# A change to a kernel

A Trainium2 kernel in Tile for eight cores. Each change is traced through the code before it is run; then its result is given, and at the end why.

## The inputs

From the reference program:

~~~python
kernel_name = 'mk_decoder_postln_d1_seqx_r4_97d4a1'
~~~

The reference program's inputs, by name, type and shape, before any split over the cores:

~~~text
x: bfloat16 [32, 128, 1024]
ctx_4096: bfloat16 [32, 128, 1024]
L0_attn_wq: bfloat16 [1024, 1024]
L0_attn_wk: bfloat16 [256, 1024]
L0_attn_wv: bfloat16 [256, 1024]
L0_attn_wo: bfloat16 [1024, 1024]
L0_xattn_weight: bfloat16 [128, 128, 3]
L0_ffn_A: bfloat16 [8, 16, 1024]
L0_ffn_B: bfloat16 [8, 1024, 16]
L0_ffn_Wr: bfloat16 [8, 1024]
L0_ffn_br: bfloat16 [8]
~~~

## The kernel

This version passes the check below.

~~~python
import math
import ml_dtypes
import numpy as np
from concourse import bass, mybir
from concourse.libnrt import PhysicalAddress, logical_to_physical_core_id
from concourse.kernels.custom_comms.operand import get_peer_info
B8 = ("core_a", "core_b", "hbm")
BF = mybir.dt.bfloat16
F32 = mybir.dt.float32
I32 = mybir.dt.int32
ACT = mybir.ActivationFunctionType
ALU = mybir.AluOpType
AX = mybir.AxisListType
ENG = mybir.EngineType
NB = 4
D = 1024
LN_EPS = 1e-5
COS_EPS = 1e-8
SCALE = 1.0 / math.sqrt(32.0)
HUGE = 3e38
SAFE = 1e18
G_BUFS = 14
def input_shard_spec():
    return {"x": (B8, None, None), "ctx_4096": (B8, None, None)}
def phys_of(logical):
    return PhysicalAddress.from_phys(logical_to_physical_core_id(logical))
def host_tables():
    ident = np.eye(128, dtype=np.float32)
    rot = np.zeros((128, 128), np.float32)
    for h in range(4):
        for d in range(16):
            rot[h * 32 + d, h * 32 + d + 16] = -1.0
            rot[h * 32 + d + 16, h * 32 + d] = 1.0
    up = np.arange(128)[None, :] >= np.arange(128)[:, None]
    mask_qk = np.where(up.T, HUGE, -HUGE).astype(np.float32)
    onehot = np.zeros((128, 64), np.float32)
    onehot[:, 31] = 1.0
    ones = np.ones((128, 128), np.float32)
    add_kq = np.where(up, 0.0, -1e30).astype(np.float32)
    bf = np.concatenate([ident, rot.T, rot, add_kq, mask_qk, ones, onehot], axis=1)
    inv = 1.0 / 10000.0 ** (np.arange(0, 32, 2, dtype=np.float32) / 32)
    fr = np.arange(128, dtype=np.float32)[:, None] * inv[None, :]
    emb = np.concatenate([fr, fr], axis=-1).T
    cs = np.concatenate([np.tile(np.cos(emb), (4, 1)), np.tile(np.sin(emb), (4, 1))], axis=1)
    return np.ascontiguousarray(bf.astype(ml_dtypes.bfloat16)), np.ascontiguousarray(cs.astype(np.float32))
def kernel(tc, ins, outs):
    nc = tc.nc
    x, ctx = ins["x"], ins["ctx_4096"]
    wq, wk, wv, wo = (ins["L0_attn_w" + s] for s in "qkvo")
    xw = ins["L0_xattn_weight"]
    fA, fB, fW, fb = (ins["L0_ffn_" + s] for s in ("A", "B", "Wr", "br"))
    out = outs[0]
    nc.scalar.preload_act_table_set("natural_log_exp_and_others")
    bf_np, cs_np = host_tables()
    bf_dram = nc.inline_tensor(bf_np, name="tab_bf")
    cs_dram = nc.inline_tensor(cs_np, name="tab_cs")
    with (
        tc.sbuf_pool(name="keep", bufs=1) as keep,
        tc.sbuf_pool(name="work", bufs=1) as work,
        tc.sbuf_pool(name="tiny", bufs=4) as tiny,
        tc.tile_pool(name="dram", bufs=1, space=bass.MemoryType.DRAM) as dram,
        tc.psum_pool(name="ps", bufs=1) as ps,
    ):
        replay = []
        def small(name):
            return ps.tile([128, 512], F32, tag="ol" if replay else "y", bufs=2 if replay else 4, name=name)
        def smallb(name):
            return ps.tile([128, 8, 128], BF, tag="y", bufs=4, name=name)
        def side(name, dtype=F32):
            return ps.tile([128, 512] if dtype == F32 else [128, 8, 128], dtype, tag="ol", bufs=2, name=name)
        def pair(name):
            t = ps.tile([128, 2, 512], F32, tag="sc", name=name)
            return [t[:, 0, :], t[:, 1, :]]
        gath = dram.tile([NB, 7, 128, D], BF, name="gath")
        wr16 = dram.tile([16, D], BF, name="wr16")
        rnd = dram.tile([NB * D + 1], F32, name="rnd")
        simd = dram.tile([2, NB * D + 4], BF, name="simd")
        x_sb = keep.tile([128, NB, D], BF, name="x_sb")
        xT = keep.tile([128, 8, 512], BF, name="xT")
        wkT = keep.tile([128, 8, 256], BF, name="wkT")
        wvT = keep.tile([128, 8, 256], BF, name="wvT")
        wqT = keep.tile([128, 8, 2, 4, 128], BF, name="wqT")
        woT = keep.tile([128, 2, 4, D], BF, name="woT")
        kT = keep.tile([128, 2, 2, 512], BF, name="kT")
        V = keep.tile([128, NB, 256], BF, name="V")
        t1 = keep.tile([128, 2, 4, 512], BF, name="t1")
        t2 = keep.tile([128, 2, 4, 512], BF, name="t2")
        attnT = keep.tile([128, 2, 4, 512], BF, name="attnT")
        S = keep.tile([128, 3, NB, D], BF, name="S")
        AT = keep.tile([128, 8, 144], BF, name="AT")
        Bt = keep.tile([128, 128, 8], BF, name="Bt")
        Wc = keep.tile([128, 3, 128], BF, name="Wc")
        brow = keep.tile([1, 8], BF, name="brow")
        tb = keep.tile([128, 832], BF, name="tb")
        cs = keep.tile([128, 256], F32, name="cs")
        epsln = keep.tile([128, 1], F32, name="epsln")
        minus_half = keep.tile([128, 1], F32, name="minus_half")
        acc = keep.tile([128, NB, 8], F32, name="acc")
        flag = keep.tile([1, 1], I32, name="flag")
        x1 = [keep.tile([128, D], BF, name=f"x1_{b}") for b in range(NB)]
        x2 = [keep.tile([128, D], BF, name=f"x2_{b}") for b in range(NB)]
        ot = [keep.tile([128, D], BF, name=f"ot_{b}") for b in range(NB)]
        loT = [keep.tile([128, 128], BF, name=f"loT_{b}") for b in range(NB)]
        ident, rotT, rot, add_kq, mask_qk, ones = (tb[:, i * 128:(i + 1) * 128] for i in range(6))
        onehot = tb[:, 768:832]
        cosb = cs[:, 0:128].unsqueeze(1).to_broadcast([128, 4, 128])
        sinb = cs[:, 128:256].unsqueeze(1).to_broadcast([128, 4, 128])
        def v4(ap):
            return ap.rearrange("p (b s) -> p b s", b=4)
        def bsl(b):
            return slice(b * 128, (b + 1) * 128)
        junk = keep.tile([128, 512], BF, name="junk")
        nc.vector.memset(junk[:], 0.0)
        nc.sync.dma_start(out=tb[:, 0:128], in_=bf_dram[:, 0:128])
        for b in range(NB):
            nc.sync.dma_start(out=x_sb[:, b, :], in_=x[b, :, :])
        p = ps.tile([128, 512], F32, tag="ol", bufs=2, name="warm")
        for _ in range(9):
            nc.tensor.matmul(p[:], junk[:, 0:128], junk[:], start=True, stop=True)
        for c in range(2):
            nc.sync.dma_start_transpose(wkT[:, :, bsl(c)], wk[bsl(c), :])
        wq_parts = []
        def load_wq(c):
            for r in range(4):
                t = work.tile([128, D], BF, tag="g", bufs=G_BUFS, name="wqn")
                nc.sync.dma_start_transpose(t[:].rearrange("p (i o) -> p i o", i=8), wq[bsl(c * 4 + r), :])
                wq_parts.append(t)
        nc.sync.dma_start(out=cs[:], in_=cs_dram[:, :])
        nc.sync.dma_start(out=tb[:, 128:832], in_=bf_dram[:, 128:832])
        load_wq(0)
        for c in range(2):
            nc.sync.dma_start_transpose(wvT[:, :, bsl(c)], wv[bsl(c), :])
        e = [work.tile([128, D], BF, tag="g", bufs=G_BUFS, name=f"cx{b}") for b in range(NB)]
        for b in range(NB):
            nc.sync.dma_start(out=e[b][:], in_=ctx[b, :, :])
        load_wq(1)
        for t in range(8):
            nc.sync.dma_start_transpose(woT[:, :, :, bsl(t)].rearrange("p c r o -> p (c r) o"), wo[bsl(t), :])
        xwn = work.tile([128, 128, 3], BF, name="xwn")
        nc.sync.dma_start(out=xwn[:], in_=xw[:, :, :])
        nc.sync.dma_start(out=brow[:], in_=fb[:].unsqueeze(0))
        for i in range(2):
            nc.sync.dma_start(out=wr16[i * 8:(i + 1) * 8, :], in_=fW[:, :])
        bn = work.tile([128, 8, 8, 16], BF, name="bn")
        nc.sync.dma_start(out=bn[:].rearrange("p h o r -> p h (o r)"),
                          in_=fB[:, :, :].rearrange("h (p o) r -> p h (o r)", o=8))
        nc.sync.dma_start_transpose(AT[:, :, 0:128], fA[:, :, :].rearrange("h r d -> (h r) d"))
        nc.sync.dma_start_transpose(AT[:, :, 128:144], wr16[:, :])
        nc.vector.memset(epsln[:], LN_EPS)
        nc.vector.memset(minus_half[:], -0.5)
        for b in range(NB):
            p = smallb("xp")
            for i in range(8):
                nc.tensor.transpose(p[:, i, :], x_sb[:, b, bsl(i)], ident)
            (nc.scalar.copy if b % 2 else nc.vector.tensor_copy)(xT[:, :, bsl(b)], p[:])
        kps = []
        for c in range(2):
            p = small("kp")
            for i in range(8):
                nc.tensor.matmul(p[:], wkT[:, i, bsl(c)], xT[:, i, :], start=(i == 0), stop=(i == 7))
            kc = work.tile([128, 512], BF, tag="kc", bufs=2, name="kc")
            ks = work.tile([128, 512], BF, tag="ks", bufs=2, name="ks")
            nc.vector.tensor_mul(v4(kc[:]), v4(p[:]), cosb)
            nc.vector.tensor_mul(v4(ks[:]), v4(p[:]), sinb)
            kps.append((kc, ks))
        for c in range(2):
            kc, ks = kps[c]
            p1, p2 = small("k1"), small("k2")
            nc.tensor.matmul(p1[:], ident, kc[:], start=True, stop=False)
            nc.tensor.matmul(p1[:], rotT, ks[:], start=False, stop=True)
            nc.scalar.copy(kT[:, 0, c, :], p1[:])
            nc.tensor.matmul(p2[:], rot, kc[:], start=True, stop=False)
            nc.tensor.matmul(p2[:], ident, ks[:], start=False, stop=True)
            nc.scalar.copy(kT[:, 1, c, :], p2[:])
        def v_proj(b):
            p = small("vp")
            for i in range(8):
                nc.tensor.matmul(p[:, 0:256], xT[:, i, bsl(b)], wvT[:, i, :], start=(i == 0), stop=(i == 7))
            nc.scalar.copy(V[:, b, :], p[:, 0:256])
        def keep_warm(n):
            p = ps.tile([128, 512], F32, tag="ol", bufs=2, name="warm")
            for _ in range(n):
                nc.tensor.matmul(p[:], junk[:, 0:128], junk[:], start=True, stop=True)
        def q_proj(c, g):
            p = small("qp")
            for i in range(8):
                nc.tensor.matmul(p[:], wqT[:, i, c, g, :], xT[:, i, :], start=(i == 0), stop=(i == 7))
            nc.vector.tensor_mul(v4(t1[:, c, g, :]), v4(p[:]), cosb)
            nc.vector.tensor_mul(v4(t2[:, c, g, :]), v4(p[:]), sinb)
        def q_perm(c):
            for r in range(4):
                nc.vector.tensor_copy(wqT[:, :, c, :, r * 32:(r + 1) * 32],
                                      wq_parts[c * 4 + r][:].rearrange("p (i g d) -> p i g d", i=8, g=4))
        q_perm(0)
        for g in range(4):
            q_proj(0, g)
        probs = {}
        def att_scores(c, b, h):
            sc = ps.tile([128, 2, 512], F32, tag="sc", name="sc")
            on_pe = c == 1
            if on_pe:
                for j in range(2):
                    nc.tensor.matmul(sc[:, j, :].rearrange("p (g q) -> p g q", g=4), ident,
                                     add_kq.unsqueeze(1).to_broadcast([128, 4, 128]), start=True, stop=False)
            for v, t in ((0, t1), (1, t2)):
                for j in range(2):
                    r = h * 2 + j
                    rs = slice(r * 32, (r + 1) * 32)
                    nc.tensor.matmul(sc[:, j, :].rearrange("p (g q) -> p g q", g=4),
                                     kT[rs, v, c, bsl(b)], t[rs, c, :, bsl(b)],
                                     start=(v == 0 and not on_pe), stop=(v == 1))
            P = work.tile([128, 2, 4, 128], BF, tag="P", bufs=4, name="P")
            Pv = P[:].rearrange("p r g q -> p (r g) q")
            nc.scalar.activation(P[:].rearrange("p r g q -> p r (g q)"), sc[:], ACT.Exp, scale=SCALE,
                                 accum_out=acc[:, b, c * 4 + h:c * 4 + h + 1])
            if not on_pe:
                nc.gpsimd.affine_select(out=Pv, in_=Pv, pattern=[[0, 8], [1, 128]], compare_op=ALU.is_ge,
                                        fill=0.0, base=0, channel_multiplier=-1)
            probs[c, b, h] = P
        def att_values(c, b, h):
            P = probs.pop((c, b, h))
            ol = ps.tile([128, 2, 2, 128], F32, tag="ol", bufs=2, name="ol")
            for u in (1, 0):
                for j in range(2):
                    hv = (c * 4 + h * 2 + j) * 32
                    lhs = ones[:, 0:32] if u else V[:, b, hv:hv + 32]
                    for g in range(4):
                        nc.tensor.matmul(ol[g * 32:(g + 1) * 32, u, j, :], lhs, P[:, j, g, :],
                                         start=True, stop=True)
            lr = work.tile([128, 2, 128], F32, tag="lr", bufs=2, name="lr")
            nc.scalar.activation(lr[:], ol[:, 1], ACT.Ln)
            rr = work.tile([128, 2, 128], F32, tag="rr", bufs=2, name="rr")
            nc.scalar.activation(rr[:], lr[:], ACT.Exp, scale=-1.0, accum_out=acc[:, b, c * 4 + 2 + h:c * 4 + 3 + h])
            nc.vector.tensor_mul(attnT[:, c, h * 2:h * 2 + 2, bsl(b)], ol[:, 0], rr[:])
        def attention_true_max(c, b):
            bs = bsl(b)
            ol = ps.tile([128, 2, 512], F32, tag="sc", name="olm")[:, 0, :]
            for r in range(4):
                rs = slice(r * 32, (r + 1) * 32)
                hv = (c * 4 + r) * 32
                s = side("sm")
                for g in range(4):
                    for v, t in ((0, t1), (1, t2)):
                        nc.tensor.matmul(s[:, bsl(g)], t[rs, c, g, bs], kT[rs, v, c, bs], start=(v == 0), stop=(v == 1))
                sm = work.tile([128, 4, 128], F32, tag="sm", name="sm")
                nc.vector.tensor_tensor(sm[:], v4(s[:]), mask_qk.unsqueeze(1).to_broadcast([128, 4, 128]), ALU.min)
                m = tiny.tile([128, 4], F32, tag="m", name="m")
                nc.vector.tensor_reduce(m[:], sm[:], axis=AX.X, op=ALU.max)
                nm = tiny.tile([128, 4], F32, tag="nmx", name="nmx")
                nc.vector.tensor_scalar(nm[:], m[:], -SCALE, None, ALU.mult)
                pm = work.tile([128, 4, 128], BF, tag="P", bufs=4, name="pm")
                z = tiny.tile([128, 4], F32, tag="zx", name="zx")
                for g in range(4):
                    nc.scalar.activation(pm[:, g, :], sm[:, g, :], ACT.Exp, bias=nm[:, g:g + 1], scale=SCALE,
                                         accum_out=z[:, g:g + 1])
                rz = tiny.tile([128, 4], F32, tag="rzx", name="rzx")
                nc.vector.reciprocal(rz[:], z[:])
                nc.vector.tensor_mul(pm[:], pm[:], rz[:].unsqueeze(2).to_broadcast([128, 4, 128]))
                pt = side("pt", BF)
                for g in range(4):
                    nc.tensor.transpose(pt[:, g, :], pm[:, g, :], ident)
                pts = work.tile([128, 512], BF, tag="ks", bufs=2, name="pts")
                nc.vector.tensor_copy(v4(pts[:]), pt[:, 0:4, :])
                for g in range(4):
                    nc.tensor.matmul(ol[g * 32:(g + 1) * 32, bsl(r)], V[:, b, hv:hv + 32], pts[:, bsl(g)],
                                     start=True, stop=True)
            nc.vector.tensor_copy(attnT[:, c, :, bs], v4(ol))
        live = {}
        def stats(key, h):
            d = live[key]
            if "st" not in d:
                d["st"] = tiny.tile([128, 2, 6], F32, tag="st", name="st")
            nc.vector.bn_stats(d["st"][:, h, :], d["y"][h][:])
        def norm_scale(key):
            d = live[key]
            mv = tiny.tile([128, 2], F32, tag="mv", name="mv")
            nc.vector.bn_aggr(mv[:], d["st"][:])
            lv = tiny.tile([128, 1], F32, tag="lv", name="lv")
            nc.gpsimd.tensor_add(lv[:], mv[:, 1:2], epsln[:])
            rs = tiny.tile([128, 1], F32, tag="rs", name="rs")
            nc.gpsimd.tensor_tensor(rs[:], lv[:], minus_half[:], ALU.pow)
            d["mv"], d["rs"] = mv, rs
        def norm_apply(key, dst):
            d = live.pop(key)
            mv, rs, y = d["mv"], d["rs"], d["y"]
            nb = tiny.tile([128, 1], F32, tag="nb", name="nb")
            nc.vector.tensor_scalar(nb[:], mv[:, 0:1], rs[:], -1.0, ALU.mult, ALU.mult)
            nc.vector.tensor_scalar(dst[:, 0:512], y[0][:], mv[:, 0:1], rs[:], ALU.subtract, ALU.mult)
            nc.scalar.activation(dst[:, 512:1024], y[1][:], ACT.Identity, bias=nb[:], scale=rs[:])
        def stage_a(b, step):
            key = ("A", b)
            if step in "xy":
                h = "xy".index(step)
                d = live.setdefault(key, {"y": []})
                if h == 1:
                    stats(key, 0)
                if len(d["y"]) == h:
                    d["y"].append(small("y1"))
                y = d["y"][h]
                hs = slice(h * 512, (h + 1) * 512)
                nc.tensor.matmul(y[:], ident, x_sb[:, b, hs], start=True, stop=False)
                for i in range(8):
                    nc.tensor.matmul(y[:], attnT[:, i // 4, i % 4, bsl(b)], woT[:, i // 4, i % 4, hs],
                                     start=False, stop=(i == 7))
            elif step == "m":
                stats(key, 1)
                norm_scale(key)
            else:
                norm_apply(key, x1[b])
        def stage_b(b, step):
            key = ("B", b)
            if step == "x":
                if key not in live:
                    y = [small("y2a"), small("y2b")]
                    g = [work.tile([128, D], BF, tag="g", bufs=G_BUFS, name=f"g{k}") for k in range(3)]
                    live[key] = {"y": y, "g": g}
                y, g = live[key]["y"], live[key]["g"]
                nc.vector.tensor_mul(g[1][:], x1[b][:], S[:, 1, b, :])
                for h in range(2):
                    hs = slice(h * 512, (h + 1) * 512)
                    nc.tensor.matmul(y[h][:], ident, x1[b][:, hs], start=True, stop=False)
                for h in range(2):
                    hs = slice(h * 512, (h + 1) * 512)
                    nc.tensor.matmul(y[h][:], Wc[:, 1, :], g[1][:, hs], start=False, stop=False)
                for k in (0, 2):
                    nc.vector.tensor_mul(g[k][:], x1[b][:], S[:, k, b, :])
            elif step == "y":
                y, g = live[key]["y"], live[key]["g"]
                for h in range(2):
                    a0 = 1 if h == 0 else 0
                    a1 = 512 if h == 0 else 511
                    nc.tensor.matmul(y[h][:, a0:512], Wc[:, 0, :], g[0][:, h * 512 + a0 - 1:h * 512 + 511],
                                     start=False, stop=False)
                    nc.tensor.matmul(y[h][:, 0:a1], Wc[:, 2, :], g[2][:, h * 512 + 1:h * 512 + 1 + a1],
                                     start=False, stop=True)
            elif step == "m":
                stats(key, 0)
                stats(key, 1)
                norm_scale(key)
            else:
                norm_apply(key, x2[b])
        def stage_c(b, step):
            key = ("C", b)
            if step == "x":
                p = side("x2p", BF)
                for i in range(8):
                    nc.tensor.transpose(p[:, i, :], x2[b][:, bsl(i)], ident)
                if key not in live:
                    live[key] = work.tile([128, D], BF, tag="g", bufs=G_BUFS, name="x2T")
                x2T = live[key]
                nc.vector.tensor_copy(x2T[:].rearrange("p (i s) -> p i s", i=8), p[:])
            elif step == "y":
                x2T = live[key]
                f = side("f1")
                for i in range(8):
                    nc.tensor.matmul(f[:, 0:136], x2T[:, bsl(i)], AT[:, i, 0:136], start=(i == 0), stop=False)
                nc.tensor.matmul(f[:, 128:136], ones[0:1, :], brow[:], start=False, stop=True)
                nm = tiny.tile([128, 1], F32, tag="nm", name="nm")
                nc.vector.tensor_reduce(nm[:], f[:, 128:136], axis=AX.X, op=ALU.max, negate=True)
                ex = tiny.tile([128, 8], F32, tag="ex", name="ex")
                z = tiny.tile([128, 1], F32, tag="z", name="z")
                nc.scalar.activation(ex[:], f[:, 128:136], ACT.Exp, bias=nm[:], accum_out=z[:])
                live[key] = f, ex, z
            else:
                f, ex, z = live.pop(key)
                rz = tiny.tile([128, 1], F32, tag="rz", name="rz")
                nc.vector.reciprocal(rz[:], z[:])
                sx = tiny.tile([128, 8], F32, tag="sx", name="sx")
                nc.vector.tensor_scalar(sx[:], ex[:], rz[:], 16.0, ALU.mult, ALU.mult)
                lo_ = work.tile([128, 8, 16], BF, tag="lo", bufs=2, name="lo")
                nc.vector.tensor_mul(lo_[:], f[:, 0:128].rearrange("p (h r) -> p h r", h=8),
                                     sx[:].unsqueeze(2).to_broadcast([128, 8, 16]))
                p = side("lop", BF)
                nc.tensor.transpose(p[:, 0, :], lo_[:].rearrange("p h r -> p (h r)"), ident)
                nc.vector.tensor_copy(loT[b][:], p[:, 0, :])
        def stage_e(b, step):
            key = ("E", b)
            if step == "x":
                if key not in live:
                    live[key] = {"y": [small("y3a"), small("y3b")] if b == NB - 1 else pair("y3")}
                y = live[key]["y"]
                for h in range(2):
                    hs = slice(h * 512, (h + 1) * 512)
                    nc.tensor.matmul(y[h][:], ident, x2[b][:, hs], start=True, stop=False)
                for h in range(2):
                    hs = slice(h * 512, (h + 1) * 512)
                    nc.tensor.matmul(y[h][:], loT[b][:], Bt[:].rearrange("p a b -> p (a b)")[:, hs],
                                     start=False, stop=True)
            elif step == "m":
                stats(key, 0)
                stats(key, 1)
                norm_scale(key)
            else:
                norm_apply(key, ot[b])
        def guard():
            lm = tiny.tile([128, 1], F32, tag="lm", name="lm")
            nc.vector.tensor_reduce(lm[:], acc[:], axis=AX.XY, op=ALU.max)
            bad = tiny.tile([128, 1], BF, tag="bad", name="bad")
            nc.vector.tensor_scalar(bad[:], lm[:], SAFE, None, ALU.is_gt)
            pf = ps.tile([128, 512], F32, tag="ol", bufs=2, name="pf")
            nc.tensor.matmul(pf[0:1, 0:1], ones[:, 0:1], bad[:], start=True, stop=True)
            nc.vector.tensor_copy(flag[:], pf[0:1, 0:1])
        prods = []
        def products(b):
            e2 = work.tile([128, D], BF, tag="g", bufs=G_BUFS, name="e2")
            ed = work.tile([128, D], BF, tag="g", bufs=G_BUFS, name="ed")
            prods.append((e2, ed))
            nc.scalar.activation(e2[:], e[b][:], ACT.Square)
            nc.vector.memset(ed[:, 0:1], 0.0)
            nc.vector.tensor_mul(ed[:, 1:D], e[b][:, 1:D], e[b][:, 0:D - 1])
        sims = {}
        def column_sums():
            pss = sims["pss"] = small("pss")
            for j in range(2):
                for q in range(8):
                    for b in range(NB):
                        nc.tensor.matmul(pss[b * 32:(b + 1) * 32, j * 128:(j + 1) * 128], onehot[:, 31 - q:63 - q],
                                         prods[b][j][:, bsl(q)], start=(q == 0 and j == 0), stop=(q == 7),
                                         skip_group_check=True)
        def similarities():
            pss = sims["pss"]
            ss = work.tile([128, 256], F32, name="ss")
            nc.vector.tensor_copy(ss[:], pss[:, 0:256])
            lg = work.tile([128, 128], F32, name="lg")
            nc.vector.tensor_scalar(lg[:], ss[:, 0:128], COS_EPS * COS_EPS, None, ALU.max)
            nc.scalar.activation(lg[:], lg[:], ACT.Ln)
            rn = work.tile([128, 128], F32, name="rn")
            nc.scalar.activation(rn[:], lg[:], ACT.Exp, scale=-0.5)
            rns = work.tile([128, 128], F32, name="rns")
            nc.gpsimd.memset(rns[:], 0.0)
            zz = work.tile([1, 2], F32, name="zz")
            nc.gpsimd.memset(zz[:], 0.0)
            zb = work.tile([1, 8], BF, name="zb")
            nc.gpsimd.memset(zb[:], 0.0)
            nc.sync.dma_start(out=rnd[0:1].unsqueeze(0), in_=zz[:, 0:1])
            nc.sync.dma_start(out=simd[:, 0:1].rearrange("j o -> o j"), in_=zb[:, 0:2])
            nc.sync.dma_start(out=simd[:, NB * D + 1:NB * D + 4].unsqueeze(0),
                              in_=zb[:, 0:6].rearrange("o (j f) -> o j f", j=2))
            def flat(t, off, b):
                return t[off + b * D:off + (b + 1) * D].rearrange("(q t) -> q t", t=128)
            for b in range(NB):
                nc.sync.dma_start(out=flat(rnd, 1, b), in_=rn[b * 32:b * 32 + 8, :])
            for b in range(NB):
                nc.sync.dma_start(out=rns[b * 32:b * 32 + 8, :], in_=flat(rnd, 0, b))
            sim = work.tile([128, 2, 128], BF, name="sim")
            tmp = work.tile([128, 2, 128], F32, name="tmp")
            nc.gpsimd.tensor_mul(tmp[:, 1, :], ss[:, 0:128], rn[:])
            nc.gpsimd.tensor_mul(sim[:, 1, :], tmp[:, 1, :], rn[:])
            nc.gpsimd.tensor_mul(tmp[:, 0, :], ss[:, 128:256], rn[:])
            nc.gpsimd.tensor_mul(sim[:, 0, :], tmp[:, 0, :], rns[:])
            for b in range(NB):
                nc.sync.dma_start(out=simd[:, 1 + b * D:1 + (b + 1) * D].rearrange("j (q t) -> q j t", t=128),
                                  in_=sim[b * 32:b * 32 + 8])
            for k in (1, 0, 2):
                lo = 0
                for j in range(3):
                    hi = next((c for c in range(128) if (3 * c + k) // 128 > j), 128)
                    off = 2 - k + (1 if j == 2 else 0)
                    src = simd[j % 2, off:off + NB * D]
                    nc.sync.dma_start(out=S[lo:hi, k, :, :].rearrange("p b f -> p (b f)"),
                                      in_=src.partition_broadcast(hi - lo))
                    lo = hi
        def small_weights():
            bn2 = work.tile([128, 8, 8, 16], BF, name="bn2")
            nc.vector.tensor_copy(bn2[:], bn[:].rearrange("p h o r -> p o h r"))
            p = smallb("bp")
            for i in range(8):
                nc.tensor.transpose(p[:, i, :], bn2[:, i].rearrange("p h r -> p (h r)"), ident)
            nc.scalar.copy(Bt[:].rearrange("p a b -> p b a"), p[:])
            p = smallb("xwp")
            for k in range(3):
                nc.tensor.transpose(p[:, k, :], xwn[:, :, k], ident)
            nc.scalar.copy(Wc[:], p[:, 0:3, :])
        done = []
        def run(text):
            for t in text.split():
                done.append(t)
                kind, n = t[0], int(t[1])
                if kind in "SP":
                    (att_scores if kind == "S" else att_values)(n, int(t[2]), "ab".index(t[3]))
                elif kind in "ABCE":
                    {"A": stage_a, "B": stage_b, "C": stage_c, "E": stage_e}[kind](n, t[2])
                elif kind == "Q":
                    q_proj(1, n)
                elif kind == "Y":
                    column_sums()
                elif kind == "G":
                    guard()
                elif kind == "T":
                    similarities()
                elif kind == "W":
                    small_weights()
                elif kind == "V":
                    v_proj(n)
                elif kind == "H":
                    tc.mark_branch_hint_location("row_max", "LikelyTaken")
                elif kind == "J":
                    keep_warm(n)
        q_perm(1)
        for b in range(NB):
            products(b)
        with tc.collective(replica_groups=[list(range(8))], shared_outs=[gath[:]], sems=4) as cc:
            def finish(b):
                for arm in tc.SwitchCoreId(engines=[ENG.Pool, ENG.SP], n=128):
                    r = arm.logical % 8
                    if r == 0:
                        if b == 0:
                            cc.wait_entry_barrier(synchronizes=[gath[:]])
                        ov = out[:, :, :].rearrange("(r b) p f -> b r p f", b=NB)
                        nc.sync.dma_start(out=ov[b, 0], in_=ot[b][:])
                        inc = 0
                        for q in range(1, 8):
                            peer = get_peer_info(phys_of(arm.logical + q), arm.pa)
                            inc += peer.peer_dma_mask.bit_count()
                        cc.wait_inc(cc.sems[b], inc, acquire=[gath[:]])
                        nc.sync.dma_start(out=ov[b, 1:8], in_=gath[b])
                    else:
                        peer = get_peer_info(arm.pa, phys_of(arm.logical - r))
                        cc.remote_dma(gath[b, r - 1], ot[b][:], remote_sem=cc.sems[b],
                                      pid=peer.peer_pid, routing_id=peer.peer_routing_id,
                                      dma_engine_mask=peer.peer_dma_mask)
            def check_sums():
                fv = nc.values_load(flag[0:1, 0:1], min_val=0, max_val=128)
                with tc.If(fv > 0, preferred_fallthrough_block=True, label="row_max"):
                    for b in range(NB):
                        for c in range(2):
                            attention_true_max(c, b)
                    replay.append(True)
                    run(" ".join(sorted((t for t in done if t[0] in "ABCE"), key=lambda t: (t[1], t[0]))))
                    replay.pop()
            with tc.manual_schedule(engines={ENG.PE, ENG.Activation, ENG.DVE}):
                run("S00a V0 V1 P00a S00b V2 V3 P00b S01a Q0 P01a S01b Q1 P01b Y0 T0 S02a Q2 P02a S02b Q3 P02b "
                    "S10a W0 P10a S10b J3 P10b S11a J2 A0x P11a S11b A0y P11b S03a A1x A0m P03a S03b A0n A1y P03b "
                    "S12a B0x A1m P12a S12b B0y A1n P12b S13a A2x B0m P13a S13b B0n A2y P13b B1x C0x A2m B1y C0y G0 "
                    "A2n C0z A3x B1m H0 E0x B1n B2x A3y E0m C1x B2y E0n")
                check_sums()
                finish(0)
                run("A3m C1y B2m A3n C1z B3x B2n E1x C2x B3y E1m C2y B3m E1n")
                finish(1)
                run("C2z B3n E2x C3x E2m C3y E2n C3z")
                finish(2)
                run("E3x E3m E3n")
                finish(3)
~~~

## The check

Each version is built for the chip and then run in the instruction-level simulator with its race detector on. The run must end, and the outputs must be finite and agree with the reference within bounds. A version can fail by a data race, a semaphore race, a deadlock, NaN or inf, wrong values, a read of memory that it has not written, or a refusal by the build. The simulator fills memory that was never written with NaN and refuses most reads of bytes that still belong to an earlier tile. Tile gives a tile its slot at its first write; tiles of one tag take their slots in the order in which the code first writes them, while other ready work may be reordered; a deadlock over slots is found when the kernel is built. The race detector takes semaphore waits and drains, with what follows from them, as order. Queue order serves between TensorE's matmuls and transposes, except in the row-tile case below; on another engine it does not order a compute instruction's write after an earlier compute instruction's read, whatever the distance. It also counts as data races, when nothing orders them, two engines on one PSUM bank and 32-partition quadrant, reads included; two matmuls from different row tiles of one tiling mode into one bank and quadrant; and two Pool instructions in which different Q7 cores both read or both write the same 16 partitions, the cores being counted from each operand's start partition. A wait on an engine's compute instruction covers its earlier compute instructions. Most reads of SBUF or PSUM bytes last written under another tensor's name are refused, padding included.

## Change 1, to the kernel above

~~~diff
--- before.py
+++ after.py
@@ -57,7 +57,7 @@
     with (
         tc.sbuf_pool(name="keep", bufs=1) as keep,
         tc.sbuf_pool(name="work", bufs=1) as work,
-        tc.sbuf_pool(name="tiny", bufs=4) as tiny,
+        tc.sbuf_pool(name="tiny", bufs=8) as tiny,
         tc.tile_pool(name="dram", bufs=1, space=bass.MemoryType.DRAM) as dram,
         tc.psum_pool(name="ps", bufs=1) as ps,
     ):
@@ -71,7 +71,7 @@
         def pair(name):
             t = ps.tile([128, 2, 512], F32, tag="sc", name=name)
             return [t[:, 0, :], t[:, 1, :]]
-        gath = dram.tile([NB, 7, 128, D], BF, name="gath")
+        gath = [dram.tile([7, 128, D], BF, name=f"gath{b}") for b in range(NB)]
         wr16 = dram.tile([16, D], BF, name="wr16")
         rnd = dram.tile([NB * D + 1], F32, name="rnd")
         simd = dram.tile([2, NB * D + 4], BF, name="simd")
@@ -93,10 +93,9 @@
         brow = keep.tile([1, 8], BF, name="brow")
         tb = keep.tile([128, 832], BF, name="tb")
         cs = keep.tile([128, 256], F32, name="cs")
-        epsln = keep.tile([128, 1], F32, name="epsln")
         minus_half = keep.tile([128, 1], F32, name="minus_half")
         acc = keep.tile([128, NB, 8], F32, name="acc")
-        flag = keep.tile([1, 1], I32, name="flag")
+        flags = [keep.tile([1, 1], I32, name=f"flag{g}") for g in range(2)]
         x1 = [keep.tile([128, D], BF, name=f"x1_{b}") for b in range(NB)]
         x2 = [keep.tile([128, D], BF, name=f"x2_{b}") for b in range(NB)]
         ot = [keep.tile([128, D], BF, name=f"ot_{b}") for b in range(NB)]
@@ -111,6 +110,7 @@
             return slice(b * 128, (b + 1) * 128)
         junk = keep.tile([128, 512], BF, name="junk")
         nc.vector.memset(junk[:], 0.0)
+        nc.vector.memset(minus_half[:], -0.5)
         nc.sync.dma_start(out=tb[:, 0:128], in_=bf_dram[:, 0:128])
         for b in range(NB):
             nc.sync.dma_start(out=x_sb[:, b, :], in_=x[b, :, :])
@@ -146,8 +146,6 @@
                           in_=fB[:, :, :].rearrange("h (p o) r -> p h (o r)", o=8))
         nc.sync.dma_start_transpose(AT[:, :, 0:128], fA[:, :, :].rearrange("h r d -> (h r) d"))
         nc.sync.dma_start_transpose(AT[:, :, 128:144], wr16[:, :])
-        nc.vector.memset(epsln[:], LN_EPS)
-        nc.vector.memset(minus_half[:], -0.5)
         for b in range(NB):
             p = smallb("xp")
             for i in range(8):
@@ -275,9 +273,9 @@
             d = live[key]
             mv = tiny.tile([128, 2], F32, tag="mv", name="mv")
             nc.vector.bn_aggr(mv[:], d["st"][:])
+            rs = tiny.tile([128, 1], F32, tag="rs", name="rs")
             lv = tiny.tile([128, 1], F32, tag="lv", name="lv")
-            nc.gpsimd.tensor_add(lv[:], mv[:, 1:2], epsln[:])
-            rs = tiny.tile([128, 1], F32, tag="rs", name="rs")
+            nc.vector.tensor_scalar(lv[:], mv[:, 1:2], LN_EPS, None, ALU.add)
             nc.gpsimd.tensor_tensor(rs[:], lv[:], minus_half[:], ALU.pow)
             d["mv"], d["rs"] = mv, rs
         def norm_apply(key, dst):
@@ -392,14 +390,15 @@
                 norm_scale(key)
             else:
                 norm_apply(key, ot[b])
-        def guard():
+        def guard(group):
+            n = NB // 2
             lm = tiny.tile([128, 1], F32, tag="lm", name="lm")
-            nc.vector.tensor_reduce(lm[:], acc[:], axis=AX.XY, op=ALU.max)
+            nc.vector.tensor_reduce(lm[:], acc[:, group * n:(group + 1) * n, :], axis=AX.XY, op=ALU.max)
             bad = tiny.tile([128, 1], BF, tag="bad", name="bad")
             nc.vector.tensor_scalar(bad[:], lm[:], SAFE, None, ALU.is_gt)
             pf = ps.tile([128, 512], F32, tag="ol", bufs=2, name="pf")
             nc.tensor.matmul(pf[0:1, 0:1], ones[:, 0:1], bad[:], start=True, stop=True)
-            nc.vector.tensor_copy(flag[:], pf[0:1, 0:1])
+            nc.vector.tensor_copy(flags[group][:], pf[0:1, 0:1])
         prods = []
         def products(b):
             e2 = work.tile([128, D], BF, tag="g", bufs=G_BUFS, name="e2")
@@ -485,7 +484,7 @@
                 elif kind == "Y":
                     column_sums()
                 elif kind == "G":
-                    guard()
+                    guard(n)
                 elif kind == "T":
                     similarities()
                 elif kind == "W":
@@ -493,51 +492,53 @@
                 elif kind == "V":
                     v_proj(n)
                 elif kind == "H":
-                    tc.mark_branch_hint_location("row_max", "LikelyTaken")
+                    tc.mark_branch_hint_location(f"row_max{n}", "LikelyTaken")
                 elif kind == "J":
                     keep_warm(n)
         q_perm(1)
         for b in range(NB):
             products(b)
-        with tc.collective(replica_groups=[list(range(8))], shared_outs=[gath[:]], sems=4) as cc:
+        with tc.collective(replica_groups=[list(range(8))], shared_outs=[t[:] for t in gath], sems=4) as cc:
             def finish(b):
                 for arm in tc.SwitchCoreId(engines=[ENG.Pool, ENG.SP], n=128):
                     r = arm.logical % 8
                     if r == 0:
                         if b == 0:
-                            cc.wait_entry_barrier(synchronizes=[gath[:]])
+                            cc.wait_entry_barrier(synchronizes=[t[:] for t in gath])
                         ov = out[:, :, :].rearrange("(r b) p f -> b r p f", b=NB)
                         nc.sync.dma_start(out=ov[b, 0], in_=ot[b][:])
                         inc = 0
                         for q in range(1, 8):
                             peer = get_peer_info(phys_of(arm.logical + q), arm.pa)
                             inc += peer.peer_dma_mask.bit_count()
-                        cc.wait_inc(cc.sems[b], inc, acquire=[gath[:]])
-                        nc.sync.dma_start(out=ov[b, 1:8], in_=gath[b])
+                        cc.wait_inc(cc.sems[b], inc, acquire=[gath[b][:]])
+                        nc.sync.dma_start(out=ov[b, 1:8], in_=gath[b][:])
                     else:
                         peer = get_peer_info(arm.pa, phys_of(arm.logical - r))
-                        cc.remote_dma(gath[b, r - 1], ot[b][:], remote_sem=cc.sems[b],
+                        cc.remote_dma(gath[b][r - 1], ot[b][:], remote_sem=cc.sems[b],
                                       pid=peer.peer_pid, routing_id=peer.peer_routing_id,
                                       dma_engine_mask=peer.peer_dma_mask)
-            def check_sums():
-                fv = nc.values_load(flag[0:1, 0:1], min_val=0, max_val=128)
-                with tc.If(fv > 0, preferred_fallthrough_block=True, label="row_max"):
-                    for b in range(NB):
+            def check_sums(group):
+                fv = nc.values_load(flags[group][0:1, 0:1], min_val=0, max_val=128)
+                with tc.If(fv > 0, preferred_fallthrough_block=True, label=f"row_max{group}"):
+                    batches = range(group * NB // 2, (group + 1) * NB // 2)
+                    for b in batches:
                         for c in range(2):
                             attention_true_max(c, b)
                     replay.append(True)
-                    run(" ".join(sorted((t for t in done if t[0] in "ABCE"), key=lambda t: (t[1], t[0]))))
+                    run(" ".join(sorted((t for t in done if t[0] in "ABCE" and int(t[1]) in batches), key=lambda t: (t[1], t[0]))))
                     replay.pop()
             with tc.manual_schedule(engines={ENG.PE, ENG.Activation, ENG.DVE}):
-                run("S00a V0 V1 P00a S00b V2 V3 P00b S01a Q0 P01a S01b Q1 P01b Y0 T0 S02a Q2 P02a S02b Q3 P02b "
-                    "S10a W0 P10a S10b J3 P10b S11a J2 A0x P11a S11b A0y P11b S03a A1x A0m P03a S03b A0n A1y P03b "
-                    "S12a B0x A1m P12a S12b B0y A1n P12b S13a A2x B0m P13a S13b B0n A2y P13b B1x C0x A2m B1y C0y G0 "
-                    "A2n C0z A3x B1m H0 E0x B1n B2x A3y E0m C1x B2y E0n")
-                check_sums()
+                run("S00a V0 V1 P00a S00b V2 V3 P00b Y0 S01a T0 Q0 P01a S01b Q1 P01b S02a Q2 P02a S02b Q3 P02b "
+                    "S10a W0 P10a S10b J3 P10b S11a J1 A0x P11a S11b A0y P11b S03a A0m A1x P03a S03b A0n A1y P03b "
+                    "S12a B0x A1m B0y P12a S12b A1n B0m J2 P12b S13a A2x B0n B1x P13a C0x A2y S13b B1y C0y A2m P13b C0z G0 B1m E0x A2n "
+                    "A3x H0 E0m B1n B2x A3y E0n")
+                check_sums(0)
                 finish(0)
-                run("A3m C1y B2m A3n C1z B3x B2n E1x C2x B3y E1m C2y B3m E1n")
+                run("C1x B2y C1y B2m G1 C1z E1x A3m B2n A3n H1 E1m C2x B3x C2y E1n B3y C2z")
+                check_sums(1)
                 finish(1)
-                run("C2z B3n E2x C3x E2m C3y E2n C3z")
+                run("E2x B3m E2m B3n E2n")
                 finish(2)
-                run("E3x E3m E3n")
+                run("C3x C3y C3z E3x E3m E3n")
                 finish(3)
~~~

### Trace

1. The diff in order.
 - `tiny` goes from 4 to 8 bufs.
 - `gath` becomes four DRAM tiles `[7,128,D]`.
 - `epsln` is removed; `flag` becomes `flags[0..1]`.
 - The `minus_half` memset moves up.
 - `lv` is now a VectorE `tensor_scalar` with an immediate.
 - `guard(group)` reduces half of `acc`.
 - `H` and the `If` labels carry a group number.
 - The collective's `shared_outs`, barrier, `acquire`, remote destination and final read index `gath[b]`.
 - `check_sums(group)` filters the replay.
 - The run strings are reordered (tags `y` 4, `ol` 2, `sc` 1 of two banks, `g` 14).

2. Space: does doubling `tiny` overflow SBUF? Bytes per partition, each tile rounded up to 32.
 - `keep`: x_sb and xT 16384; wkT and wvT 8192; wqT and woT 32768; kT 4096; V 2048; t1, t2 and attnT 24576; S 24576; AT 2304; Bt 2048; Wc 768; brow 32; tb 1664; cs 1024; minus_half 32; acc 128; flags 64; x1, x2 and ot 24576; loT 1024; junk 1024. Sum 147328.
 - `work`: g 28672; xwn 768; bn and bn2 4096; kc and ks 4096; P 8192; lr and rr 4096; sm 2048; lo 512; ss 1024; lg, rn and rns 1536; zz and zb 64; sim 512; tmp 1024. Sum 56640.
 - `tiny`: 15 tags of 32 and `st` of 64 make 544; times 8 is 4352.
 - Total 208320. The Trainium skill's SBUF page gives about 208 KiB usable, 212992, so about 4.6 KB remain. PSUM stays at 4+2+2 = 8 banks.

3. `norm_scale`. Does anything still read `epsln`? Its only reader was the removed `gpsimd.tensor_add`. The new `nc.vector.tensor_scalar(lv[:], mv[:, 1:2], LN_EPS, None, ALU.add)` has SBUF operands and an fp32 immediate, which VectorE takes. Pool's `pow` reads `lv` and `minus_half`, both written earlier by VectorE; these are tracked cross-engine dependencies. `rs` and `lv` have separate tags, so swapping their creation changes no slot.

4. Guard coverage: is all of `acc[:, 0:2, :]` written before `G0`? Scores write columns `c*4+h`: 0, 1, 4, 5. Values write `c*4+2+h`: 2, 3, 6, 7. Batches 0 and 1 need c=0 and c=1; `P10b` and `P11b` come well before `G0`. Batches 2 and 3 finish at `P12b` and `P13b`, before `G1`. Each `flags[group]` is written by its own guard before its `values_load`, and H0 and H1 each precede their own `If`. Covered.

5. `y` slots on the main path, four available, with PE, ACT and VectorE in program order.
 - A0x 1, A0y 2, A1x 3; A0n leaves 1; A1y 2; B0x 4; A1n leaves 2.
 - A2x 3; B0n leaves 1; B1x 3; A2y 4; A2n leaves 2.
 - A3x 3; B1n leaves 1; B2x 3; A3y 4.
 - After the first `If`: B2n leaves 2, A3n 0, B3x 2, B3n 0, E3x 2.
 No first write needs a release that is issued later. Earlier, `pss` at Y0 follows the `vp` tiles, each released by its ACT copy, and T0 copies it out before Q0.

6. `ol` slots. `f1` is held from Cy to Cz. C0y holds one while P13b uses the other, released by its VectorE multiply before the `lop` of C0z. C1y holds one while `pf` of G1 uses the other, released by the flag copy before C1z. C2y to C2z has only E1n and B3y between, which use none. `sc`: E0x follows S13b's Exp; E1x follows E0n; E2x follows E1n and the second `If`. No cycle.

7. Does the first replay find slots with all four `y` held by B2 and A3? Under `replay`, `small` takes tag `ol`, two bufs; C0z and G0 have released both. A0 uses two and frees them at n, then B0 two, then C0 one or two; E0 uses `pair` on `sc`. Enough.

8. Replay contents. Group 0: `range(0, 2)`; `done` then holds A0, A1, B0, B1, C0 and E0, all through their final steps. C1 and E1 come after, so they read the replayed `x2[1]`. Group 1: `range(2, 4)` selects A2, A3, B2, C2 and partial B3x, B3y. Is the unfinished B3 restarted on the right tiles? `if key not in live` is false, so the replay reuses its `y` and `g`; `ident` with `start=True` begins the sums again, and B3m follows outside. `run` also appends replayed tokens to `done`, but the first replay's are all batches 0 and 1, filtered out of the second. C2's key was popped by C2z, so a new x2T is made.

9. Data order under the new strings. B0x needs x1[0]: A0n earlier. B1x follows A1n; B2x follows A2n; B3x follows A3n. C0x follows B0n, C1x follows B1n, C2x follows B2n, C3x follows B3n. E0x follows C0z, E1x C1z, E2x C2z, E3x C3z. `stats(key, 0)` for A sits in step y, before m. S, Bt and Wc are written by T0 and W0 before B0x and E0x. Y0's products are issued before the schedule starts.

10. `g`: 8 wq parts and 4 `cx` take 12 of 14; the 8 product tiles take 2 free slots and then those freed by `q_perm`. The products end at Y0, leaving ample room for 3 per B and 1 per C, even with B3's three held over a replay.

11. Collective. Could the root read `gath[b]` early, or a shape mismatch? A peer writes `gath[b][r - 1]`, `[128, D]`, rows 0 to 6; the root reads `gath[b][:]`, `[7,128,D]`, into `ov[b, 1:8]`. Each batch has its own `cc.sems[b]`, and `wait_inc(cc.sems[b], inc, acquire=[gath[b][:]])` names exactly the tile read next, `inc` being the sum of the seven masks. All four tiles are in `shared_outs` and in the barrier's `synchronizes` list. `ot[1]` is sent after the second `If`, and group 1's replay leaves `ot` alone.

12. Weighing. No fault was met. The riskiest new access is the second replay's rewrite of the sums of the half-finished B3, closed by `if key not in live` with `start=True`; next is the final read of `gath[b]`, closed by its `wait_inc`. The SBUF margin is thin but positive. The forecast is a pass.

Verdict before the run: it passes the check (chance of passing: 85 in 100).

### Result

The version passed the check.

## Why change 1 passed

A near version deadlocked:

~~~text
concourse.bass_interp.DeadlockException: Deadlock detected!
Tile st_1928 (needed by I-1349, BassTileConditionalBlock from kernel.py::523) is waiting for a slot of tag 'st' (without tag= or offset=, a tile's tag is its name) of pool 'tiny' (bufs=4); only 1 of that tag's slots is held (by st_1319), but this control-flow block can't start until as many are free as its body uses.
If the tiles on a line above must be live at the same time, raise bufs= for their tag or give some of them another tag.
Core 0, ins I-2095, BassTileSwitchBlock from kernel.py::503 deadlocked waiting for instruction I-2032, InstActivation from kernel.py::287 to complete in instruction I-2095
[cut]
~~~

From that version to this one:

~~~diff
--- before.py
+++ after.py
@@ -58,5 +58,5 @@
         tc.sbuf_pool(name="keep", bufs=1) as keep,
         tc.sbuf_pool(name="work", bufs=1) as work,
-        tc.sbuf_pool(name="tiny", bufs=4) as tiny,
+        tc.sbuf_pool(name="tiny", bufs=8) as tiny,
         tc.tile_pool(name="dram", bufs=1, space=bass.MemoryType.DRAM) as dram,
         tc.psum_pool(name="ps", bufs=1) as ps,
~~~

The fragile place is the first `If`, and the line that keeps it right is `tc.sbuf_pool(name="tiny", bufs=8)`.

Before `check_sums(0)` the string runs `A3y`, whose `stats(key, 0)` creates batch 3's `st`. `A3m`, which aggregates it, runs only after the `If`, so one `st` slot is held across the block. The filtered replay runs five steps that each make a new `st`: `A0y`, `A1y`, `B0m`, `B1m` and `E0m`.

The rule comes from the message: "this control-flow block can't start until as many are free as its body uses". With `bufs=4` only one slot was held, so three were free. Five tiles of one tag can use all four slots, and the held one cannot come free before the block. With eight, seven are free for at most five tiles.

`st_1319` is likely A3's tile, since no other `st` is open at the first `If` and none at the second. The exact count demanded is not printed.

The original kernel also held A3's `st` with `bufs=4`. Its unfiltered replay included `A3y`, which writes that same tile inside the body. That is likely what protected it (not run separately); the filter `int(t[1]) in batches` removed it.

On a chip. No chip run of this version is shown, and a pass in the simulator leaves that open.

The trace in hindsight. The pass was forecast without meeting the place where it could break. Step 7 tested the block's slots for `ol` and `sc` only; step 2 counted `tiny` as bytes, never as slots held across the `If`. Step 9 noted that `stats(key, 0)` sits in step y but did not carry A3's open `st` into the block. The recount of step 2 stands: 147328 + 56640 + 4352 = 208320 bytes, and steps 5 and 6 recount the same. The run settles the space margin and the `y`, `ol` and `sc` slots on the checker's schedule.

To carry over. When a replay inside an `If` is narrowed or split, count for every pool tag the tiles still held across the block and those its body creates, against `bufs`, small statistics tiles included.
